# A change to a kernel

A Trainium2 kernel in Tile for eight cores. Each change is traced through the code before it is run; then its result is given, and at the end why.

## The inputs

From the reference program:

~~~python
kernel_name = 'mk_adj_ffn_d2_adj_r2_a02c66'
~~~

The reference program's inputs, by name, type and shape, before any split over the cores:

~~~text
x: bfloat16 [128, 64, 128]
adj: bfloat16 [128, 64, 64]
L0_gnn_W: bfloat16 [128, 128]
L0_gnn_a: bfloat16 [256, 1]
L0_ffn_Wr: bfloat16 [128, 8]
L0_ffn_W1s: bfloat16 [128, 512]
L0_ffn_b1s: bfloat16 [512]
L0_ffn_W2s: bfloat16 [512, 128]
L0_ffn_b2s: bfloat16 [128]
L0_ffn_W1p: bfloat16 [8, 128, 512]
L0_ffn_b1p: bfloat16 [8, 512]
L0_ffn_W2p: bfloat16 [8, 512, 128]
L0_ffn_b2p: bfloat16 [8, 128]
L1_gnn_W_t: bfloat16 [128, 128]
L1_gnn_b_t: bfloat16 [128]
L1_gnn_W_h: bfloat16 [128, 128]
L1_gnn_theta: bfloat16 [128, 128]
L1_ffn_Wg: bfloat16 [128, 8]
L1_ffn_bg: bfloat16 [8]
L1_ffn_W1: bfloat16 [8, 128, 256]
L1_ffn_b1: bfloat16 [8, 256]
L1_ffn_W2: bfloat16 [8, 256, 128]
L1_ffn_b2: bfloat16 [8, 128]
~~~

## The kernel

This version passes the check below.

~~~python
from contextlib import ExitStack
from concourse import mybir
from concourse.masks import make_identity
BF = mybir.dt.bfloat16
F32 = mybir.dt.float32
ACT = mybir.ActivationFunctionType
ALU = mybir.AluOpType
AX = mybir.AxisListType
ENG = mybir.EngineType
D = 128
GR = [(0, 2), (2, 4), (6, 2)]
TIE = 2.0 ** -20
def input_shard_spec():
    ax = ("core_a", "core_b", "hbm")
    return {"x": (ax, None, None), "adj": (ax, None, None)}
class Weaver:
    def __init__(self):
        self.flags = {}
        self.now = 0.0
    def set(self, flag, lat=0.0):
        self.flags[flag] = self.now + lat
    def run(self, streams):
        st = [[t, i, g, None] for i, (t, g) in enumerate(streams)]
        while st:
            ready = []
            for s in st:
                if s[3] is None:
                    ready.append((s[0], s[1], s))
                elif s[3] in self.flags:
                    ready.append((max(s[0], self.flags[s[3]]), s[1], s))
            assert ready, [s[3] for s in st]
            t, _, s = min(ready, key=lambda r: r[:2])
            self.now = max(self.now, t)
            s[3] = None
            try:
                y = next(s[2])
            except StopIteration:
                st.remove(s)
                continue
            if isinstance(y, str):
                s[0], s[3] = t, y
            else:
                s[0] = t + y
def kernel(tc, ins, outs):
    nc = tc.nc
    out = outs[0]
    with ExitStack() as es:
        cp = es.enter_context(tc.sbuf_pool(name="const", bufs=1))
        hp = es.enter_context(tc.sbuf_pool(name="hid", bufs=3))
        tp = es.enter_context(tc.sbuf_pool(name="tmp", bufs=3))
        pu = es.enter_context(tc.psum_pool(name="pu", bufs=2))
        pd = es.enter_context(tc.psum_pool(name="pd", bufs=2))
        pm = es.enter_context(tc.psum_pool(name="pm", bufs=2))
        es.enter_context(tc.manual_schedule(engines={ENG.PE, ENG.Activation, ENG.DVE, ENG.Pool, ENG.SP}))
        def cst(shape, dt, name):
            return cp.tile(shape, dt, name=name)
        def pmt(shape, dt):
            return pm.tile(shape, dt, name="mm")
        x_v = ins["x"].rearrange("(k b) t d -> (b t) k d", b=2)
        adj_v = ins["adj"].rearrange("(k b) i j -> (b i) k j", b=2)
        adj_b = ins["adj"].rearrange("(k b) i j -> b i k j", b=2)
        x_sb = cst([128, 8, D], BF, "x")
        adj_sb = cst([128, 8, 64], BF, "adj")
        A_bd = cst([128, 8, 128], BF, "Abd")
        W_sb = cst([128, D], BF, "W0")
        a_sb = cst([128, 2], BF, "a0")
        Wr_sb = cst([128, 8], BF, "Wr")
        b1raw = cst([52, 128], BF, "b1raw")
        b2cat = cst([9, D], BF, "b2cat")
        W1 = cst([128, 9, 512], BF, "W1")
        W2 = cst([128, 9, 4, D], BF, "W2")
        G3 = cst([128, 3, D], BF, "G3")
        bt = cst([1, D], BF, "bt")
        Wg_sb = cst([128, 8], BF, "Wg")
        bg = cst([1, 8], BF, "bg")
        b2r = cst([8, D], BF, "b2r")
        V1 = cst([128, 8, 256], BF, "V1")
        V2 = cst([128, 8, 2, D], BF, "V2")
        def ldx(eng, g):
            k0, n = GR[g]
            eng.dma_start(x_sb[:, k0:k0 + n, :], x_v[:, k0:k0 + n, :])
        def lda(eng, g):
            k0, n = GR[g]
            eng.dma_start(adj_sb[:, k0:k0 + n, :], adj_v[:, k0:k0 + n, :])
        ldx(nc.sync, 0)
        nc.scalar.dma_start(W_sb[:], ins["L0_gnn_W"][:, :])
        lda(nc.sync, 0)
        nc.scalar.dma_start(a_sb[:], ins["L0_gnn_a"].rearrange("(c f) o -> f (c o)", c=2))
        ldx(nc.sync, 1)
        nc.sync.dma_start(adj_sb[:, 2:8, :], adj_v[:, 2:8, :])
        nc.sync.dma_start(Wr_sb[:], ins["L0_ffn_Wr"][:, :])
        nc.sync.dma_start(b1raw[0:32, :], ins["L0_ffn_b1p"].rearrange("e (c f) -> (e c) f", c=4))
        nc.sync.dma_start(b1raw[32:36, :], ins["L0_ffn_b1s"].rearrange("(c f) -> c f", c=4))
        nc.sync.dma_start(b1raw[36:52, :], ins["L1_ffn_b1"].rearrange("e (c f) -> (e c) f", c=2))
        def lde(e):
            w1 = ins["L0_ffn_W1s"][:, :] if e == 8 else ins["L0_ffn_W1p"][e, :, :]
            w2 = ins["L0_ffn_W2s"] if e == 8 else ins["L0_ffn_W2p"][e, :, :]
            nc.sync.dma_start(W1[:, e, :], w1)
            nc.sync.dma_start(W2[:, e, :, :], w2.rearrange("(c f) d -> f c d", c=4))
        lde(0)
        lde(1)
        ldx(nc.sync, 2)
        for e in range(2, 9):
            lde(e)
        nc.sync.dma_start(b2cat[0:8, :], ins["L0_ffn_b2p"][:, :])
        nc.sync.dma_start(b2cat[8:9, :], ins["L0_ffn_b2s"].rearrange("(o d) -> o d", o=1))
        for i, nm in enumerate(["theta", "W_t", "W_h"]):
            nc.sync.dma_start(G3[:, i, :], ins["L1_gnn_" + nm][:, :])
        nc.sync.dma_start(bt[:], ins["L1_gnn_b_t"].rearrange("(o d) -> o d", o=1))
        nc.sync.dma_start(Wg_sb[:], ins["L1_ffn_Wg"][:, :])
        nc.sync.dma_start(bg[:], ins["L1_ffn_bg"].rearrange("(o d) -> o d", o=1))
        nc.sync.dma_start(b2r[:], ins["L1_ffn_b2"][:, :])
        nc.scalar.preload_act_table_set("natural_log_exp_and_others")
        ident = cst([128, 128], BF, "ident")
        make_identity(nc, ident[:])
        eps6 = cst([128, 1], F32, "eps6")
        nc.vector.memset(eps6[:], 1e-6)
        eps5 = cst([128, 1], F32, "eps5")
        nc.vector.memset(eps5[:], 1e-5)
        ones1 = cst([1, 128], BF, "ones1")
        nc.vector.memset(ones1[:], 1.0)
        onec = cst([128, 1], BF, "onec")
        nc.vector.memset(onec[:], 1.0)
        P_bd = cst([128, 8, 128], BF, "Pbd")
        nc.vector.memset(P_bd[:], 0.0)
        mhalf = cst([128, 8], F32, "mhalf")
        nc.gpsimd.memset(mhalf[:], -0.5)
        tie = cst([128, 8], F32, "tie")
        nc.gpsimd.iota(tie[:], pattern=[[1, 8]], base=0, channel_multiplier=0, allow_small_or_imprecise_dtypes=True)
        nc.gpsimd.tensor_scalar(tie[:], tie[:], -TIE, None, op0=ALU.mult)
        mT = [cst([9, 8, 128], BF, f"mT{i}") for i in range(2)]
        W = Weaver()
        b1T = cst([128, 52], F32, "b1T")
        wa = cst([128, 2, 64], BF, "wa")
        nWh = cst([128, D], BF, "nWh")
        bgt = cst([128, 8], F32, "bgt")
        AT = cst([128, 8, 128], BF, "AT")
        ladj = cst([128, 8, 64], F32, "ladj")
        xn = {}
        xT = {}
        for i in "abcd":
            xn[i] = cst([128, 8, D], BF, f"xn{i}")
            xT[i] = cst([128, 8, 128], BF, f"xT{i}")
        stt = cst([128, 4, 8, 6], F32, "stats")
        mvt = cst([128, 4, 8, 2], F32, "mv")
        rst = cst([128, 4, 8], F32, "rstd")
        x1 = cst([128, 8, D], F32, "x1")
        x2 = cst([128, 8, D], F32, "x2")
        x2m = cst([128, 8, D], F32, "x2m")
        x3 = cst([128, 8, D], F32, "x3")
        x4 = cst([128, 8, D], F32, "x4")
        yo = cst([128, 8, D], BF, "yo")
        def prep_wa():
            WT_ps = pmt([128, 128], BF)
            nc.tensor.transpose(WT_ps[:], W_sb[:], ident[:])
            WT = cst([128, 128], BF, "WT")
            nc.vector.tensor_copy(WT[:], WT_ps[:])
            wa_ps = pmt([128, 2], F32)
            nc.tensor.matmul(wa_ps[:], lhsT=WT[:], rhs=a_sb[:], start=True, stop=True)
            nc.vector.tensor_copy(wa[:], wa_ps[:].unsqueeze(2).to_broadcast([128, 2, 64]))
        def prep_b1():
            b1T_ps = pmt([128, 52], BF)
            nc.tensor.transpose(b1T_ps[:], b1raw[:], ident[0:52, 0:52])
            nc.vector.tensor_copy(b1T[:], b1T_ps[:])
        def layernorm(g, src, l, fast=False):
            k0, n = GR[g]
            s = slice(k0, k0 + n)
            li = "abcd".index(l)
            for k in range(k0, k0 + n):
                nc.vector.bn_stats(stt[:, li, k, :], src[:, k, :])
                yield 0.2
            for k in range(k0, k0 + n):
                nc.vector.bn_aggr(mvt[:, li, k, :], stt[:, li, k, :])
            rs = rst[:, li, s]
            if fast:
                yield 0.2 + 0.08 * n
                nc.scalar.activation(rs, mvt[:, li, s, 1], ACT.Ln, bias=eps5[:])
                nc.scalar.activation(rs, rs, ACT.Exp, scale=-0.5)
                yield 0.6
            else:
                nc.vector.tensor_scalar(rs, mvt[:, li, s, 1], 1e-5, None, op0=ALU.add)
                nc.gpsimd.tensor_tensor(rs, rs, mhalf[:, 0:n], op=ALU.pow)
                yield 0.7 + 0.25 * n
            for k in range(k0, k0 + n):
                eng = nc.vector if (g == 0 and fast and k % 2 == 0) else nc.gpsimd
                eng.tensor_scalar(xn[l][:, k, :], src[:, k, :], mvt[:, li, k, 0:1], rst[:, li, k:k + 1],
                                  op0=ALU.subtract, op1=ALU.mult)
            yield 0.4 if (g == 0 and fast) else 0.3 + 0.24 * n
            ps = pmt([128, n, 128], BF)
            for k in range(n):
                nc.tensor.transpose(ps[:, k, :], xn[l][:, k0 + k, :], ident[:])
            nc.vector.tensor_copy(xT[l][:, s, :], ps[:])
            yield 0.45 + 0.14 * n
        e_t = cst([128, 8, 64], F32, "e")
        mx = cst([128, 8], F32, "mx")
        sm = cst([128, 8], F32, "sm")
        wh = cst([128, 8, D], BF, "wh")
        pt = cst([128, 8, 128], BF, "pt")
        def bc(v, n, m):
            return v.unsqueeze(2).to_broadcast([128, n, m])
        def gnn0(g):
            k0, n = GR[g]
            s = slice(k0, k0 + n)
            if g == 0:
                prep_wa()
            yield from layernorm(g, x_sb, "a", fast=g < 2)
            if g < 2:
                sl = s if g == 0 else slice(k0, 8)
                nc.scalar.activation(ladj[:, sl, :], adj_sb[:, sl, :], ACT.Ln, bias=eps6[:], scale=1.0)
            xt = xT["a"]
            z = pmt([128, n, 64], F32)
            nc.tensor.matmul(z[0:64, :, :], lhsT=wa[:, 1, :], rhs=xt[:, s, 0:64], start=True, stop=False, skip_group_check=True)
            nc.tensor.matmul(z[64:128, :, :], lhsT=wa[:, 1, :], rhs=xt[:, s, 64:128], start=True, stop=False, skip_group_check=True)
            for k in range(n):
                nc.tensor.matmul(z[:, k, :], lhsT=xt[:, k0 + k, :], rhs=wa[:, 0, :], start=False, stop=(k == n - 1), skip_group_check=True)
            wh_ps = pmt([128, n, D], F32)
            for k in range(n):
                nc.tensor.matmul(wh_ps[:, k, :], lhsT=xt[:, k0 + k, :], rhs=W_sb[:], start=True, stop=True)
            e = e_t[:, s, :]
            nc.vector.tensor_scalar(e, z[:], 0.2, None, op0=ALU.mult)
            nc.vector.tensor_tensor(e, e, z[:], op=ALU.max)
            nc.vector.tensor_tensor(e, e, ladj[:, s, :], op=ALU.add)
            nc.vector.tensor_reduce(mx[:, s], e, axis=AX.X, op=ALU.max)
            nc.vector.tensor_tensor(e, e, bc(mx[:, s], n, 64), op=ALU.subtract)
            if g == 0:
                nc.scalar.copy(wh[:, s, :], wh_ps[:])
            else:
                nc.vector.tensor_copy(wh[:, s, :], wh_ps[:])
            yield 0.5 + 0.4 * n
            if g == 0:
                for b in range(2):
                    q = slice(64 * b, 64 * b + 64)
                    nc.scalar.activation(P_bd[q, s, q], e_t[q, s, :], ACT.Exp)
                yield 0.7
            else:
                nc.scalar.activation(e, e, ACT.Tanh, scale=-0.5)
                yield 0.5
                nc.gpsimd.tensor_scalar(e, e, 1.0, None, op0=ALU.add)
                yield 0.6
                nc.vector.reciprocal(e, e)
                yield 0.5
                for b in range(2):
                    q = slice(64 * b, 64 * b + 64)
                    nc.gpsimd.tensor_scalar(P_bd[q, s, q], e_t[q, s, :], 2.0, -1.0, op0=ALU.mult, op1=ALU.add)
                yield 0.6
            pt_ps = pmt([128, n, 128], BF)
            for k in range(n):
                nc.tensor.transpose(pt_ps[:, k, :], P_bd[:, k0 + k, :], ident[:])
            nc.vector.tensor_copy(pt[:, s, :], pt_ps[:])
            yield 0.45 + 0.14 * n
            s_ps = pmt([128, n], F32)
            for k in range(n):
                nc.tensor.matmul(s_ps[:, k:k + 1], lhsT=pt[:, k0 + k, :], rhs=onec[:], start=True, stop=True)
            o_ps = pmt([128, n, D], F32)
            for k in range(n):
                nc.tensor.matmul(o_ps[:, k, :], lhsT=pt[:, k0 + k, :], rhs=wh[:, k0 + k, :], start=True, stop=True)
            nc.vector.reciprocal(sm[:, s], s_ps[:])
            for k in range(n):
                nc.vector.scalar_tensor_tensor(x1[:, k0 + k, :], o_ps[:, k, :], sm[:, k0 + k:k0 + k + 1], x_sb[:, k0 + k, :], op0=ALU.mult, op1=ALU.add)
            yield 0.4 + 0.2 * n
            if g == 0:
                prep_b1()
            yield from layernorm(g, x1, "b", fast=g == 0)
            W.set(f"l0{g}")
            yield from router(g, 0, xT["b"], Wr_sb, tie)
        def adjnorm():
            yield "l00"
            nc.gpsimd.memset(A_bd[0:64, :, 64:128], 0.0)
            nc.gpsimd.memset(A_bd[64:128, :, 0:64], 0.0)
            for b in range(2):
                q = slice(b * 64, b * 64 + 64)
                nc.sync.dma_start(A_bd[q, :, q], adj_b[b])
            nc.gpsimd.memset(mT[0][:], 1.0)
            nc.sync.dma_start(V1[:], ins["L1_ffn_W1"].rearrange("e d f -> d e f"))
            nc.sync.dma_start(V2[:], ins["L1_ffn_W2"].rearrange("e (c f) d -> f e c d", c=2))
            yield "l01"
            yield 2.0
            nrm = cst([128, 8], F32, "nrm")
            nc.vector.tensor_reduce(nrm[:], A_bd[:], axis=AX.X, op=ALU.add)
            nc.vector.tensor_scalar(nrm[:], nrm[:], 1e-6, None, op0=ALU.add)
            nc.gpsimd.tensor_tensor(nrm[:], nrm[:], mhalf[:], op=ALU.pow)
            nc.gpsimd.tensor_tensor(A_bd[:], A_bd[:], bc(nrm[:], 8, 128), op=ALU.mult)
            nc.gpsimd.tensor_scalar(nWh[:], G3[:, 2, :], -1.0, None, op0=ALU.mult)
            yield 7.0
            for h in range(2):
                ps = pmt([128, 4, 128], BF)
                for k in range(4):
                    nc.tensor.transpose(ps[:, k, :], A_bd[:, h * 4 + k, :], ident[:])
                nc.vector.tensor_tensor(AT[:, h * 4:h * 4 + 4, :], ps[:], bc(nrm[:, h * 4:h * 4 + 4], 4, 128), op=ALU.mult)
                yield 1.0
            bg_ps = pmt([128, 8], F32)
            nc.tensor.matmul(bg_ps[:], lhsT=ones1[:], rhs=bg[:], start=True, stop=True)
            nc.vector.tensor_tensor(bgt[:], bg_ps[:], tie[:], op=ALU.add)
        lg = [cst([128, 8, 8], F32, f"lg{i}") for i in range(2)]
        m8 = [cst([128, 8, 8], F32, f"m8{i}") for i in range(2)]
        mk = [cst([128, 8, 8], F32, f"mk{i}") for i in range(2)]
        mkb = [cst([128, 8, 8], BF, f"mkb{i}") for i in range(2)]
        cc_t = cst([128, 8], F32, "cc")
        dd_t = cst([128, 8, 8], F32, "dd")
        def router(g, i, xt, Wsb, bias):
            k0, n = GR[g]
            s = slice(k0, k0 + n)
            ps = pmt([128, n, 8], F32)
            for k in range(n):
                nc.tensor.matmul(ps[:, k, :], lhsT=xt[:, k0 + k, :], rhs=Wsb[:], start=True, stop=True)
            l = lg[i][:, s, :]
            nc.vector.tensor_tensor(l, ps[:], bias[:].unsqueeze(1).to_broadcast([128, n, 8]), op=ALU.add)
            yield 0.3
            for k in range(k0, k0 + n):
                nc.vector.max(m8[i][:, k, :], lg[i][:, k, :])
            m = mk[i][:, s, :]
            m2 = m8[i][:, s, 1:2].to_broadcast([128, n, 8])
            nc.vector.tensor_tensor(m, l, m2, op=ALU.is_ge)
            yield 0.2
            if i == 0:
                nc.vector.tensor_tensor(cc_t[:, s], m8[i][:, s, 0], m8[i][:, s, 1], op=ALU.add)
                d = dd_t[:, s, :]
                nc.vector.scalar_tensor_tensor(d, bc(cc_t[:, s], n, 8), -0.5, l, op0=ALU.mult, op1=ALU.add)
                yield 0.3
                nc.scalar.activation(d, d, ACT.Tanh)
                yield 0.3
                nc.vector.tensor_scalar(d, d, 0.5, 0.5, op0=ALU.mult, op1=ALU.add)
                nc.vector.tensor_tensor(m, m, d, op=ALU.mult)
            W.set(f"mk{i}{g}")
            nc.gpsimd.tensor_copy(mkb[i][:, s, :], m)
            yield 0.8
            t_ps = pmt([8, n, 128], BF)
            for k in range(n):
                nc.tensor.transpose(t_ps[:, k, :], mkb[i][:, k0 + k, :], ident[:])
            nc.vector.tensor_copy(mT[i][0:8, s, :], t_ps[:])
            yield 0.4 + 0.14 * n
            W.set(f"mT{i}{g}")
        hts = {0: cst([128, 3, 4, 768], BF, "h0"), 1: cst([128, 3, 2, 768], BF, "h1")}
        def combine(layer, g, e, dn):
            k0, n = GR[g]
            s = slice(k0, k0 + n)
            if layer == 0 and e == 8:
                nc.vector.tensor_tensor(x2[:, s, :], dn[:], x2[:, s, :], op=ALU.add)
                W.set(f"x2{g}", 0.8)
                return
            if layer == 1 and e == 7:
                for k in range(n):
                    kk = k0 + k
                    nc.vector.scalar_tensor_tensor(yo[:, kk, :], dn[:, k, :], mk[1][:, kk, e:e + 1], x4[:, kk, :], op0=ALU.mult, op1=ALU.add)
                W.set(f"yo{g}", 0.8)
                return
            tmp = tp.tile([128, n, D], F32, name="tmp")
            nc.vector.tensor_tensor(tmp[:], dn[:], bc(mk[layer][:, s, e], n, D), op=ALU.mult)
            acc = x4 if layer else x2
            src = x1 if layer == 0 and e == 0 else acc
            nc.gpsimd.tensor_tensor(acc[:, s, :], src[:, s, :], tmp[:], op=ALU.add)
        def downs(layer, gs, e, h, hi):
            nch = 2 if layer else 4
            w2 = V2[:, e, :, :] if layer else W2[:, e, :, :]
            k0 = GR[gs[0]][0]
            for g in gs:
                g0, gn = GR[g]
                dn = pd.tile([128, gn, D], F32, name="dn")
                ex = layer == 0 and e == 8
                for k in range(gn):
                    t = slice((g0 - k0 + k) * 128, (g0 - k0 + k + 1) * 128)
                    for c in range(nch):
                        nc.tensor.matmul(dn[:, k, :], lhsT=h[:, hi, c, t], rhs=w2[:, c, :], start=(c == 0), stop=(c == nch - 1 and not ex))
                        last = k == gn - 1 and c == nch - 1
                        if c == nch - 1 and ex:
                            nc.tensor.matmul(dn[:, k, :], lhsT=mT[0][:, g0 + k, :], rhs=b2cat[:], start=False, stop=True)
                        if last:
                            combine(layer, g, e, dn)
                        yield
            return
        def main(steps):
            pend = None
            pn = 0
            cnt = [0, 0]
            for layer, gs, e, waits in steps:
                for f in waits:
                    if f not in W.flags and pend is not None:
                        for _ in pend:
                            pass
                        pend = None
                    yield f
                nch = 2 if layer else 4
                w1 = V1[:, e, :] if layer else W1[:, e, :]
                b0 = 36 + 2 * e if layer else 4 * e
                k0 = GR[gs[0]][0]
                n = sum(GR[g][1] for g in gs)
                T = n * 128
                h = hts[layer]
                hi = cnt[layer] % 3
                cnt[layer] += 1
                xf = xT["d" if layer else "b"][:, k0:k0 + n, :].rearrange("p k t -> p (k t)")
                for c in range(nch):
                    up = pu.tile([128, 1024], F32, name="up")
                    for t0 in range(0, T, 512):
                        t1 = min(T, t0 + 512)
                        nc.tensor.matmul(up[:, t0:t1], lhsT=w1[:, c * 128:(c + 1) * 128], rhs=xf[:, t0:t1], start=True, stop=True)
                    nc.scalar.activation(h[:, hi, c, 0:T], up[:, 0:T], ACT.Gelu, bias=b1T[:, b0 + c:b0 + c + 1], scale=1.0)
                    if pend is not None:
                        q = -(-pn // (nch - c)) if c < nch - 1 else pn
                        for _ in range(q):
                            next(pend, None)
                        pn -= q
                    yield 0.144 + T * 0.000833
                if pend is not None:
                    for _ in pend:
                        pass
                pend = downs(layer, gs, e, h, hi)
                pn = n * nch
                yield f"mk{layer}{gs[-1]}"
            for _ in pend:
                pass
        f_t = cst([128, 8, D], BF, "f")
        th_t = cst([128, 8, D], F32, "th")
        o_t = cst([128, 8, D], F32, "o")
        mn_t = cst([128, 8, D], F32, "mn")
        pre_t = cst([128, 8, D], F32, "pre")
        def gnn1(g):
            k0, n = GR[g]
            s = slice(k0, k0 + n)
            yield f"x2{g}"
            yield from layernorm(g, x2, "c")
            nc.gpsimd.tensor_scalar(x2m[:, s, :], x2[:, s, :], -2.0, None, op0=ALU.add)
            xt = xT["c"]
            f_ps = pmt([128, n, D], F32)
            for k in range(n):
                nc.tensor.matmul(f_ps[:, k, :], lhsT=xt[:, k0 + k, :], rhs=G3[:, 0, :], start=True, stop=True)
            nc.vector.tensor_copy(f_t[:, s, :], f_ps[:])
            yield 0.2
            t_ps = pmt([128, n, D], F32)
            for k in range(n):
                nc.tensor.matmul(t_ps[:, k, :], lhsT=xt[:, k0 + k, :], rhs=G3[:, 1, :], start=True, stop=False)
                nc.tensor.matmul(t_ps[:, k, :], lhsT=ones1[:], rhs=bt[:], start=False, stop=True)
            th = th_t[:, s, :]
            nc.scalar.activation(th, t_ps[:], ACT.Tanh, scale=0.5)
            yield 0.5 + 0.2 * n
            d_ps = pmt([128, n, D], F32)
            for k in range(n):
                nc.tensor.matmul(d_ps[:, k, :], lhsT=AT[:, k0 + k, :], rhs=f_t[:, k0 + k, :], start=True, stop=False)
                nc.tensor.matmul(d_ps[:, k, :], lhsT=xt[:, k0 + k, :], rhs=nWh[:], start=False, stop=True)
            th = th_t[:, s, :]
            nc.vector.scalar_tensor_tensor(th, th, 1.0, d_ps[:], op0=ALU.add, op1=ALU.mult)
            yield 0.3
            h_ps = pmt([128, n, D], F32)
            for k in range(n):
                nc.tensor.matmul(h_ps[:, k, :], lhsT=xt[:, k0 + k, :], rhs=G3[:, 2, :], start=True, stop=True)
            o = o_t[:, s, :]
            mn = mn_t[:, s, :]
            nc.vector.scalar_tensor_tensor(o, th, 0.5, h_ps[:], op0=ALU.mult, op1=ALU.add)
            yield 0.1
            nc.vector.tensor_scalar(mn, o, 0.0, 0.5, op0=ALU.min, op1=ALU.mult)
            yield 0.3 + 0.35 * n
            nc.scalar.activation(mn, mn, ACT.Tanh, scale=-1.0)
            nc.vector.scalar_tensor_tensor(pre_t[:, s, :], o, 0.0, x2m[:, s, :], op0=ALU.max, op1=ALU.add)
            yield 0.3 + 0.12 * n
            nc.vector.tensor_scalar(mn, mn, 1.0, None, op0=ALU.add)
            nc.vector.reciprocal(mn, mn)
            yield 0.1
            nc.vector.scalar_tensor_tensor(x3[:, s, :], mn, 2.0, pre_t[:, s, :], op0=ALU.mult, op1=ALU.add)
            yield 0.3
            yield from layernorm(g, x3, "d")
            W.set(f"l1{g}")
            yield from router(g, 1, xT["d"], Wg_sb, bgt)
            y_ps = pmt([128, n, D], F32)
            for k in range(n):
                nc.tensor.matmul(y_ps[:, k, :], lhsT=mT[1][0:8, k0 + k, :], rhs=b2r[:], start=True, stop=True)
            nc.vector.tensor_tensor(x4[:, s, :], y_ps[:], x3[:, s, :], op=ALU.add)
        out_v = out.rearrange("(r k b) t d -> (b t) r k d", r=8, b=2)
        def exchange(i, k0, n):
            every = cst([128, 8, n, D], BF, f"every{i}")
            ev = every[:].rearrange("p r k d -> p r (k d)")
            with tc.collective(replica_groups=[list(range(8))], shared_outs=[ev], sems=1) as cc:
                (recv,) = cc.sems
                inc = cc.remote_dma_broadcast_einops(ev, yo[:, k0:k0 + n, :].rearrange("p k d -> p (k d)"), remote_sem=recv, repeat="R p f -> S p R f")
                cc.wait_inc(recv, inc, acquire=[ev])
            for r in range(8):
                nc.sync.dma_start(out_v[:, r, k0:k0 + n, :], every[:, r, :, :])
        def ex01():
            yield "yo1"
            exchange(0, 0, 6)
        def ex2():
            yield "yo2"
            exchange(1, 6, 2)
        def mainstream():
            yield "l00"
            steps = [(0, [0], e, []) for e in range(4)]
            steps += [(0, [1], e, ["l01"] if e == 0 else []) for e in range(4)]
            steps += [(0, [0, 1], e, []) for e in range(4, 8)]
            steps += [(0, [0, 1], 8, ["mT00", "mT01"])]
            steps += [(0, [2], e, ["l02"] if e == 0 else ["mT02"] if e == 8 else []) for e in range(9)]
            steps += [(1, [0, 1], e, ["l10", "l11"] if e == 0 else []) for e in range(8)]
            steps += [(1, [2], e, ["l12"] if e == 0 else []) for e in range(8)]
            yield from main(steps)
        W.run([
            (0.0, gnn0(0)), (0.0, mainstream()), (0.5, gnn0(1)), (0.0, adjnorm()), (9.0, gnn0(2)),
            (0.0, gnn1(0)), (0.0, gnn1(1)), (0.0, gnn1(2)), (0.0, ex01()), (0.0, ex2()),
        ])
~~~

## The check

Each version is built for the chip and then run in the instruction-level simulator with its race detector on. The run must end, and the outputs must be finite and agree with the reference within bounds. A version can fail by a data race, a semaphore race, a deadlock, NaN or inf, wrong values, a read of memory that it has not written, or a refusal by the build. The simulator fills memory that was never written with NaN and refuses most reads of bytes that still belong to an earlier tile. Tile gives a tile its slot at its first write; tiles of one tag take their slots in the order in which the code first writes them, while other ready work may be reordered; a deadlock over slots is found when the kernel is built.

## Change 1, to the kernel above

~~~diff
--- before.py
+++ after.py
@@ -73,9 +73,10 @@
         bt = cst([1, D], BF, "bt")
         Wg_sb = cst([128, 8], BF, "Wg")
         bg = cst([1, 8], BF, "bg")
-        b2r = cst([8, D], BF, "b2r")
+        b2r = cst([9, D], BF, "b2r")
         V1 = cst([128, 8, 256], BF, "V1")
         V2 = cst([128, 8, 2, D], BF, "V2")
+        nc.gpsimd.memset(b2r[:], -1.0)
         def ldx(eng, g):
             k0, n = GR[g]
             eng.dma_start(x_sb[:, k0:k0 + n, :], x_v[:, k0:k0 + n, :])
@@ -109,7 +110,7 @@
         nc.sync.dma_start(bt[:], ins["L1_gnn_b_t"].rearrange("(o d) -> o d", o=1))
         nc.sync.dma_start(Wg_sb[:], ins["L1_ffn_Wg"][:, :])
         nc.sync.dma_start(bg[:], ins["L1_ffn_bg"].rearrange("(o d) -> o d", o=1))
-        nc.sync.dma_start(b2r[:], ins["L1_ffn_b2"][:, :])
+        nc.sync.dma_start(b2r[0:8, :], ins["L1_ffn_b2"][:, :])
         nc.scalar.preload_act_table_set("natural_log_exp_and_others")
         ident = cst([128, 128], BF, "ident")
         make_identity(nc, ident[:])
@@ -144,6 +145,7 @@
         stt = cst([128, 4, 8, 6], F32, "stats")
         mvt = cst([128, 4, 8, 2], F32, "mv")
         rst = cst([128, 4, 8], F32, "rstd")
+        nb = cst([128, 4, 8], F32, "nb")
         x1 = cst([128, 8, D], F32, "x1")
         x2 = cst([128, 8, D], F32, "x2")
         x2m = cst([128, 8, D], F32, "x2m")
@@ -162,35 +164,51 @@
             b1T_ps = pmt([128, 52], BF)
             nc.tensor.transpose(b1T_ps[:], b1raw[:], ident[0:52, 0:52])
             nc.vector.tensor_copy(b1T[:], b1T_ps[:])
-        def layernorm(g, src, l, fast=False):
-            k0, n = GR[g]
+        def layernorm(gs, src, l, fast=False, xeng=None):
+            k0 = GR[gs[0]][0]
+            n = sum(GR[g][1] for g in gs)
             s = slice(k0, k0 + n)
             li = "abcd".index(l)
+            xeng = xeng or "vvp"
             for k in range(k0, k0 + n):
                 nc.vector.bn_stats(stt[:, li, k, :], src[:, k, :])
                 yield 0.2
             for k in range(k0, k0 + n):
                 nc.vector.bn_aggr(mvt[:, li, k, :], stt[:, li, k, :])
+            yield 0.2 + 0.075 * n
             rs = rst[:, li, s]
             if fast:
-                yield 0.2 + 0.08 * n
                 nc.scalar.activation(rs, mvt[:, li, s, 1], ACT.Ln, bias=eps5[:])
                 nc.scalar.activation(rs, rs, ACT.Exp, scale=-0.5)
-                yield 0.6
+                yield 0.55
             else:
                 nc.vector.tensor_scalar(rs, mvt[:, li, s, 1], 1e-5, None, op0=ALU.add)
                 nc.gpsimd.tensor_tensor(rs, rs, mhalf[:, 0:n], op=ALU.pow)
-                yield 0.7 + 0.25 * n
+                yield 0.6 + 0.16 * n
+            if "a" in xeng:
+                nc.vector.scalar_tensor_tensor(nb[:, li, s], mvt[:, li, s, 0], -1.0, rs, op0=ALU.mult, op1=ALU.mult)
+                yield 0.2
+            cost = dict(v=0, p=0, a=0)
             for k in range(k0, k0 + n):
-                eng = nc.vector if (g == 0 and fast and k % 2 == 0) else nc.gpsimd
-                eng.tensor_scalar(xn[l][:, k, :], src[:, k, :], mvt[:, li, k, 0:1], rst[:, li, k:k + 1],
-                                  op0=ALU.subtract, op1=ALU.mult)
-            yield 0.4 if (g == 0 and fast) else 0.3 + 0.24 * n
-            ps = pmt([128, n, 128], BF)
-            for k in range(n):
-                nc.tensor.transpose(ps[:, k, :], xn[l][:, k0 + k, :], ident[:])
-            nc.vector.tensor_copy(xT[l][:, s, :], ps[:])
-            yield 0.45 + 0.14 * n
+                w = xeng[(k - k0) % len(xeng)]
+                cost[w] += dict(v=0.24, p=0.76, a=0.26)[w]
+                if w == "a":
+                    nc.scalar.activation(xn[l][:, k, :], src[:, k, :], ACT.Identity, scale=rst[:, li, k:k + 1], bias=nb[:, li, k:k + 1])
+                else:
+                    eng = nc.vector if w == "v" else nc.gpsimd
+                    eng.tensor_scalar(xn[l][:, k, :], src[:, k, :], mvt[:, li, k, 0:1], rst[:, li, k:k + 1],
+                                      op0=ALU.subtract, op1=ALU.mult)
+                if w == "v":
+                    yield 0.1
+            yield 0.2 + max(max(cost.values()) - 0.1 * n, 0)
+            for g in gs:
+                g0, gn = GR[g]
+                ps = pmt([128, gn, 128], BF)
+                for k in range(gn):
+                    nc.tensor.transpose(ps[:, k, :], xn[l][:, g0 + k, :], ident[:])
+                nc.vector.tensor_copy(xT[l][:, g0:g0 + gn, :], ps[:])
+                yield 0.05
+            yield 0.4 + 0.1 * n
         e_t = cst([128, 8, 64], F32, "e")
         mx = cst([128, 8], F32, "mx")
         sm = cst([128, 8], F32, "sm")
@@ -203,7 +221,7 @@
             s = slice(k0, k0 + n)
             if g == 0:
                 prep_wa()
-            yield from layernorm(g, x_sb, "a", fast=g < 2)
+            yield from layernorm([g], x_sb, "a", fast=g < 2, xeng=["v", "a", "vp"][g])
             if g < 2:
                 sl = s if g == 0 else slice(k0, 8)
                 nc.scalar.activation(ladj[:, sl, :], adj_sb[:, sl, :], ACT.Ln, bias=eps6[:], scale=1.0)
@@ -227,11 +245,11 @@
             else:
                 nc.vector.tensor_copy(wh[:, s, :], wh_ps[:])
             yield 0.5 + 0.4 * n
-            if g == 0:
+            if g < 2:
                 for b in range(2):
                     q = slice(64 * b, 64 * b + 64)
                     nc.scalar.activation(P_bd[q, s, q], e_t[q, s, :], ACT.Exp)
-                yield 0.7
+                yield 0.4 + 0.1 * n
             else:
                 nc.scalar.activation(e, e, ACT.Tanh, scale=-0.5)
                 yield 0.5
@@ -260,9 +278,9 @@
             yield 0.4 + 0.2 * n
             if g == 0:
                 prep_b1()
-            yield from layernorm(g, x1, "b", fast=g == 0)
+            yield from layernorm([g], x1, "b", fast=g == 0, xeng="v" if g == 0 else "vp")
             W.set(f"l0{g}")
-            yield from router(g, 0, xT["b"], Wr_sb, tie)
+            yield from router([g], 0, xT["b"], Wr_sb, tie)
         def adjnorm():
             yield "l00"
             nc.gpsimd.memset(A_bd[0:64, :, 64:128], 0.0)
@@ -270,7 +288,8 @@
             for b in range(2):
                 q = slice(b * 64, b * 64 + 64)
                 nc.sync.dma_start(A_bd[q, :, q], adj_b[b])
-            nc.gpsimd.memset(mT[0][:], 1.0)
+            for i in range(2):
+                nc.gpsimd.memset(mT[i][:], 1.0)
             nc.sync.dma_start(V1[:], ins["L1_ffn_W1"].rearrange("e d f -> d e f"))
             nc.sync.dma_start(V2[:], ins["L1_ffn_W2"].rearrange("e (c f) d -> f e c d", c=2))
             yield "l01"
@@ -297,8 +316,9 @@
         mkb = [cst([128, 8, 8], BF, f"mkb{i}") for i in range(2)]
         cc_t = cst([128, 8], F32, "cc")
         dd_t = cst([128, 8, 8], F32, "dd")
-        def router(g, i, xt, Wsb, bias):
-            k0, n = GR[g]
+        def router(gs, i, xt, Wsb, bias):
+            k0 = GR[gs[0]][0]
+            n = sum(GR[g][1] for g in gs)
             s = slice(k0, k0 + n)
             ps = pmt([128, n, 8], F32)
             for k in range(n):
@@ -321,7 +341,8 @@
                 yield 0.3
                 nc.vector.tensor_scalar(d, d, 0.5, 0.5, op0=ALU.mult, op1=ALU.add)
                 nc.vector.tensor_tensor(m, m, d, op=ALU.mult)
-            W.set(f"mk{i}{g}")
+            for g in gs:
+                W.set(f"mk{i}{g}")
             nc.gpsimd.tensor_copy(mkb[i][:, s, :], m)
             yield 0.8
             t_ps = pmt([8, n, 128], BF)
@@ -329,8 +350,14 @@
                 nc.tensor.transpose(t_ps[:, k, :], mkb[i][:, k0 + k, :], ident[:])
             nc.vector.tensor_copy(mT[i][0:8, s, :], t_ps[:])
             yield 0.4 + 0.14 * n
-            W.set(f"mT{i}{g}")
+            for g in gs:
+                W.set(f"mT{i}{g}")
         hts = {0: cst([128, 3, 4, 768], BF, "h0"), 1: cst([128, 3, 2, 768], BF, "h1")}
+        started = set()
+        def x4src(g):
+            first = g not in started
+            started.add(g)
+            return x3 if first else x4
         def combine(layer, g, e, dn):
             k0, n = GR[g]
             s = slice(k0, k0 + n)
@@ -344,10 +371,17 @@
                     nc.vector.scalar_tensor_tensor(yo[:, kk, :], dn[:, k, :], mk[1][:, kk, e:e + 1], x4[:, kk, :], op0=ALU.mult, op1=ALU.add)
                 W.set(f"yo{g}", 0.8)
                 return
+            if layer and g == 0 and e % 2:
+                for k in range(n):
+                    kk = k0 + k
+                    nc.vector.scalar_tensor_tensor(x4[:, kk, :], dn[:, k, :], mk[1][:, kk, e:e + 1], x4[:, kk, :], op0=ALU.mult, op1=ALU.add)
+                return
             tmp = tp.tile([128, n, D], F32, name="tmp")
             nc.vector.tensor_tensor(tmp[:], dn[:], bc(mk[layer][:, s, e], n, D), op=ALU.mult)
             acc = x4 if layer else x2
-            src = x1 if layer == 0 and e == 0 else acc
+            src = acc
+            if e == 0:
+                src = x1 if layer == 0 else x4src(g)
             nc.gpsimd.tensor_tensor(acc[:, s, :], src[:, s, :], tmp[:], op=ALU.add)
         def downs(layer, gs, e, h, hi):
             nch = 2 if layer else 4
@@ -412,58 +446,62 @@
         f_t = cst([128, 8, D], BF, "f")
         th_t = cst([128, 8, D], F32, "th")
         o_t = cst([128, 8, D], F32, "o")
-        mn_t = cst([128, 8, D], F32, "mn")
+        ex_t = cst([128, 8, D], F32, "ex")
         pre_t = cst([128, 8, D], F32, "pre")
-        def gnn1(g):
-            k0, n = GR[g]
-            s = slice(k0, k0 + n)
-            yield f"x2{g}"
-            yield from layernorm(g, x2, "c")
-            nc.gpsimd.tensor_scalar(x2m[:, s, :], x2[:, s, :], -2.0, None, op0=ALU.add)
+        def gnn1(gs):
+            k0 = GR[gs[0]][0]
+            n = sum(GR[g][1] for g in gs)
+            rng = [(g, GR[g][0], GR[g][1], slice(GR[g][0], GR[g][0] + GR[g][1])) for g in gs]
+            for g in gs:
+                yield f"x2{g}"
+            yield from layernorm(gs, x2, "c")
             xt = xT["c"]
-            f_ps = pmt([128, n, D], F32)
-            for k in range(n):
-                nc.tensor.matmul(f_ps[:, k, :], lhsT=xt[:, k0 + k, :], rhs=G3[:, 0, :], start=True, stop=True)
-            nc.vector.tensor_copy(f_t[:, s, :], f_ps[:])
+            for g, g0, gn, s in rng:
+                f_ps = pmt([128, gn, D], F32)
+                for k in range(gn):
+                    nc.tensor.matmul(f_ps[:, k, :], lhsT=xt[:, g0 + k, :], rhs=G3[:, 0, :], start=True, stop=True)
+                nc.vector.tensor_copy(f_t[:, s, :], f_ps[:])
+                yield 0.3 + 0.06 * gn
+            for g, g0, gn, s in rng:
+                t_ps = pmt([128, gn, D], F32)
+                for k in range(gn):
+                    nc.tensor.matmul(t_ps[:, k, :], lhsT=xt[:, g0 + k, :], rhs=G3[:, 1, :], start=True, stop=False)
+                    nc.tensor.matmul(t_ps[:, k, :], lhsT=ones1[:], rhs=bt[:], start=False, stop=True)
+                nc.scalar.activation(th_t[:, s, :], t_ps[:], ACT.Tanh, scale=0.5)
+                yield 0.3 + 0.12 * gn
+            for g, g0, gn, s in rng:
+                d_ps = pmt([128, gn, D], F32)
+                for k in range(gn):
+                    nc.tensor.matmul(d_ps[:, k, :], lhsT=AT[:, g0 + k, :], rhs=f_t[:, g0 + k, :], start=True, stop=False)
+                    nc.tensor.matmul(d_ps[:, k, :], lhsT=xt[:, g0 + k, :], rhs=nWh[:], start=False, stop=True)
+                th = th_t[:, s, :]
+                nc.vector.scalar_tensor_tensor(th, th, 1.0, d_ps[:], op0=ALU.add, op1=ALU.mult)
+                yield 0.3 + 0.12 * gn
+            for g, g0, gn, s in rng:
+                h_ps = pmt([128, gn, D], F32)
+                for k in range(gn):
+                    nc.tensor.matmul(h_ps[:, k, :], lhsT=xt[:, g0 + k, :], rhs=G3[:, 2, :], start=True, stop=True)
+                nc.vector.scalar_tensor_tensor(o_t[:, s, :], th_t[:, s, :], 0.5, h_ps[:], op0=ALU.mult, op1=ALU.add)
+                yield 0.3 + 0.12 * gn
+            sa = slice(k0, k0 + n)
+            yield 0.3
+            nc.scalar.activation(ex_t[:, sa, :], o_t[:, sa, :], ACT.Exp)
+            for g, g0, gn, s in rng:
+                nc.vector.scalar_tensor_tensor(pre_t[:, s, :], o_t[:, s, :], 0.0, x2[:, s, :], op0=ALU.max, op1=ALU.add)
+            yield 2.0 + 0.12 * n
+            for g, g0, gn, s in rng:
+                nc.vector.scalar_tensor_tensor(x3[:, s, :], ex_t[:, s, :], 1.0, pre_t[:, s, :], op0=ALU.min, op1=ALU.add)
+                yield 0.13 * gn
             yield 0.2
-            t_ps = pmt([128, n, D], F32)
-            for k in range(n):
-                nc.tensor.matmul(t_ps[:, k, :], lhsT=xt[:, k0 + k, :], rhs=G3[:, 1, :], start=True, stop=False)
-                nc.tensor.matmul(t_ps[:, k, :], lhsT=ones1[:], rhs=bt[:], start=False, stop=True)
-            th = th_t[:, s, :]
-            nc.scalar.activation(th, t_ps[:], ACT.Tanh, scale=0.5)
-            yield 0.5 + 0.2 * n
-            d_ps = pmt([128, n, D], F32)
-            for k in range(n):
-                nc.tensor.matmul(d_ps[:, k, :], lhsT=AT[:, k0 + k, :], rhs=f_t[:, k0 + k, :], start=True, stop=False)
-                nc.tensor.matmul(d_ps[:, k, :], lhsT=xt[:, k0 + k, :], rhs=nWh[:], start=False, stop=True)
-            th = th_t[:, s, :]
-            nc.vector.scalar_tensor_tensor(th, th, 1.0, d_ps[:], op0=ALU.add, op1=ALU.mult)
-            yield 0.3
-            h_ps = pmt([128, n, D], F32)
-            for k in range(n):
-                nc.tensor.matmul(h_ps[:, k, :], lhsT=xt[:, k0 + k, :], rhs=G3[:, 2, :], start=True, stop=True)
-            o = o_t[:, s, :]
-            mn = mn_t[:, s, :]
-            nc.vector.scalar_tensor_tensor(o, th, 0.5, h_ps[:], op0=ALU.mult, op1=ALU.add)
-            yield 0.1
-            nc.vector.tensor_scalar(mn, o, 0.0, 0.5, op0=ALU.min, op1=ALU.mult)
-            yield 0.3 + 0.35 * n
-            nc.scalar.activation(mn, mn, ACT.Tanh, scale=-1.0)
-            nc.vector.scalar_tensor_tensor(pre_t[:, s, :], o, 0.0, x2m[:, s, :], op0=ALU.max, op1=ALU.add)
-            yield 0.3 + 0.12 * n
-            nc.vector.tensor_scalar(mn, mn, 1.0, None, op0=ALU.add)
-            nc.vector.reciprocal(mn, mn)
-            yield 0.1
-            nc.vector.scalar_tensor_tensor(x3[:, s, :], mn, 2.0, pre_t[:, s, :], op0=ALU.mult, op1=ALU.add)
-            yield 0.3
-            yield from layernorm(g, x3, "d")
-            W.set(f"l1{g}")
-            yield from router(g, 1, xT["d"], Wg_sb, bgt)
-            y_ps = pmt([128, n, D], F32)
-            for k in range(n):
-                nc.tensor.matmul(y_ps[:, k, :], lhsT=mT[1][0:8, k0 + k, :], rhs=b2r[:], start=True, stop=True)
-            nc.vector.tensor_tensor(x4[:, s, :], y_ps[:], x3[:, s, :], op=ALU.add)
+            yield from layernorm(gs, x3, "d")
+            for g in gs:
+                W.set(f"l1{g}")
+            yield from router(gs, 1, xT["d"], Wg_sb, bgt)
+            for g, g0, gn, s in rng:
+                y_ps = pmt([128, gn, D], F32)
+                for k in range(gn):
+                    nc.tensor.matmul(y_ps[:, k, :], lhsT=mT[1][:, g0 + k, :], rhs=b2r[:], start=True, stop=True)
+                nc.vector.tensor_tensor(x4[:, s, :], y_ps[:], x4src(g)[:, s, :], op=ALU.add)
         out_v = out.rearrange("(r k b) t d -> (b t) r k d", r=8, b=2)
         def exchange(i, k0, n):
             every = cst([128, 8, n, D], BF, f"every{i}")
@@ -491,6 +529,6 @@
             steps += [(1, [2], e, ["l12"] if e == 0 else []) for e in range(8)]
             yield from main(steps)
         W.run([
-            (0.0, gnn0(0)), (0.0, mainstream()), (0.5, gnn0(1)), (0.0, adjnorm()), (9.0, gnn0(2)),
-            (0.0, gnn1(0)), (0.0, gnn1(1)), (0.0, gnn1(2)), (0.0, ex01()), (0.0, ex2()),
+            (0.0, gnn0(0)), (0.0, mainstream()), (0.5, gnn0(1)), (0.0, adjnorm()), (7.0, gnn0(2)),
+            (0.0, gnn1([0, 1])), (0.0, gnn1([2])), (0.0, ex01()), (0.0, ex2()),
         ])
~~~

### Trace

1. Hunks in order.
   - `b2r` grows from 8 to 9 partitions and gets a Pool memset of -1.0. Its DMA is narrowed to `b2r[0:8, :]`.
   - A new const tile `nb` [128,4,8] F32 is added.
   - `layernorm` takes a list of groups, an engine string and an ACT path. Transposes run per group through tag "mm".
   - `gnn0` uses the new calls, and group 1 gets the Exp path.
   - `adjnorm` memsets both `mT` tiles.
   - `router` takes a list of groups.
   - `x4src` and `started` are added. `combine` gains a fused odd-expert path for group 0 and a new source for e==0.
   - `mn_t` becomes `ex_t`. `gnn1` is batched, its ELU is rewritten and `x2m` is no longer used.
   - The stream list starts `gnn0(2)` at 7.0 and merges `gnn1(0)` with `gnn1(1)`.

2. `b2r`: does the memset race with the load? `nc.gpsimd.memset(b2r[:], -1.0)` covers partitions 0-8, and the later DMA on SP covers 0-7. Both touch the same tile and the memset is coded first, so Tile's tracking gives a write-after-write wait. Row 8 keeps -1.0, which bf16 holds exactly. The DMA source is [8,128], matching `b2r[0:8, :]`. The Pool memset depends on nothing, so SP cannot be stuck behind it for good.

3. `mT[1]` row 8: is it written before the matmul reads it? The old code read `mT[1][0:8, ...]`; the new code reads all 9 partitions. The loop `nc.gpsimd.memset(mT[i][:], 1.0)` runs when `adjnorm` passes "l00". The layer-1 router, which writes `mT[1][0:8, s, :]`, runs only after the "x2" flags, far later. For `mT[0]`, `router([0], ...)` yields 0.3 before any copy into `mT[0]`. `adjnorm`, ready at the flag's time, therefore runs first. Row 8 is 1.0 and rows 0-7 are overwritten afterwards.

4. ELU algebra: are the values kept? The old code made max(o,0) + x2 - 2 + 2/(1+tanh(-min(o,0)/2)). The last term equals 1 + exp(min(o,0)), so x3 = x2 + elu(o). The new code makes `pre = max(o,0) + x2` and `x3 = min(exp(o),1) + pre`, which is the old x3 plus 1. The constant is the same along a whole row, so mean subtraction in `layernorm(gs, x3, "d")` removes it. For x4, `mT[1][:, ...]` against 9 rows of `b2r` adds 1.0 × -1.0, so `y_ps` carries the -1. The books balance provided every x4 receives x3 once and y once. o is built from normalized rows and weights, so overflow of Exp is not expected.

5. `x4src`: can x3 be added twice, or x4 be read unwritten? Readers are the e==0 `combine` and the y add. The first call per group returns x3 and the second returns x4. Both calls happen as the code is emitted, in the same order as the writes to x4.
   - If combine comes first: x4 = x3 + tmp, then x4 = y + x4.
   - If the y add comes first: x4 = y + x3, then x4 += tmp.
   - Experts 1 to 6 come after e==0 in `main`, so their x4 exists.

6. Could the y add be emitted after the e==7 write of `yo`, losing y? For [0,1], `main` waits on "mk11" after e=0. The y add follows that flag by 0.8 + 0.4 + 0.84 = 2.04. Each later step has two chunks of 0.144 + 0.640, or 1.57, so seven steps give about 11. For group 2 the lag is 0.8 + 0.4 + 0.28 = 1.48, against seven steps of 0.71, about 5. The y add comes first in both.

7. `layernorm` by hand.
   - Group 0 uses "v", so both k run on DVE.
   - Group 1 uses "a" with k=2..5. `nb = mean * -1 * rstd` is written for slice 2:6 before ACT reads `nb[:, li, k:k + 1]`, and Identity gives x·rstd - mean·rstd. The Trainium skill's ScalarE page allows per-partition pointer operands for both scale and bias, and lists cheap functions such as identity as filler in every set.
   - Group 2 uses "vp".
   - The batched [0,1] call has n=6: "vvp" gives k=2 and k=5 to Pool, and `mhalf[:, 0:6]` fits in 8 columns.
   - Pool touches only SBUF operands here. `cost` has a key for each letter used.

8. PSUM: do the batched shapes fit a bank? The router's `ps` is 6·8·4 = 192 bytes. `t_ps` is 6·128·2 = 1536 bytes. The per-group F32 tiles reach 4·128·4 = 2048 bytes, exactly one bank. `pu` still takes four banks, `pd` two and `pm` two, eight in all. Every "mm" tile is filled and drained with no yield between, so interleaved streams cannot hold both slots while asking for a third.

9. Start at 7.0: does `gnn0(2)` read `ladj[:, 6:8]` before it exists? Group 1 writes `sl = slice(2, 8)` right after its first layernorm. Its time is 0.5 + 0.8 + 0.5 + 0.55 + 0.2 + 0.84 + 0.05 + 0.8 = 4.24, before 7.0. `wa` is emitted at 0.0. The group 1 Exp path writes only the diagonal blocks of `P_bd`; the rest is the early zero memset. Its input has the row maximum subtracted, so it is at most 0.

10. Flags: does anything wait on a name never set? The merged `gnn1` waits on "x20" then "x21", both set by e==8. It sets "l10" and "l11", and `router` sets mk and mT flags for each g. `main` waits on "l12" only after the [2] e=8 downs could set "x22": those are flushed when "l10" is missing, or drained in the next step. `adjnorm` emits `AT`, `nWh` and `bgt` within roughly ten units after "l01", while x2 needs all nine experts first.

11. Operands of the new DVE forms: `dn[:, k, :]` from PSUM with `mk` scalar and x4 from SBUF uses one PSUM tensor. `y_ps` with x3 or x4 likewise. The min-add reads two SBUF tensors, both starting at partition 0, so the different-quadrant hang does not arise. `x2m` is allocated but neither written nor read. Space grows by 128 bytes for `nb`; `ex_t` replaces `mn_t` at the same size.

12. Weighing: no fault survived. The riskiest new access is the ninth row of `mT[1]` and `b2r` carrying the -1 correction. It is closed by `nc.gpsimd.memset(mT[i][:], 1.0)` and `nc.gpsimd.memset(b2r[:], -1.0)`. Next is the x4 ordering, closed by `x4src`. What remains is numeric drift near routing ties, which should be small. The forecast is a pass.

Verdict before the run: it passes the check (chance of passing: 90 in 100).

### Result

The version passed the check.

## Why change 1 passed

A near version read memory that it had not written, or went out of bounds:

~~~text
concourse.bass_interp.WorkerFailure: Worker process crashed during simulation: 1 (exit code 1), 2 (exit code 1), 3 (exit code 1), 4 (exit code 1), 5 (exit code 1), 6 (exit code 1), 7 (exit code 1), 8 (exit code 1)
Worker 1 raised RuntimeError: Attempt to read data for sbuf tensor x4_215 (id: 54) accessed memory that's uninitialized
(The other workers' errors are in this exception's `raised`, and on stderr.)
~~~

From that version to this one:

~~~diff
--- before.py
+++ after.py
@@ -77,4 +77,5 @@
         V1 = cst([128, 8, 256], BF, "V1")
         V2 = cst([128, 8, 2, D], BF, "V2")
+        nc.gpsimd.memset(b2r[:], -1.0)
         def ldx(eng, g):
             k0, n = GR[g]
@@ -112,5 +113,4 @@
         nc.sync.dma_start(b2r[0:8, :], ins["L1_ffn_b2"][:, :])
         nc.scalar.preload_act_table_set("natural_log_exp_and_others")
-        nc.gpsimd.memset(b2r[:], -1.0)
         ident = cst([128, 128], BF, "ident")
         make_identity(nc, ident[:])
@@ -354,4 +354,9 @@
                 W.set(f"mT{i}{g}")
         hts = {0: cst([128, 3, 4, 768], BF, "h0"), 1: cst([128, 3, 2, 768], BF, "h1")}
+        started = set()
+        def x4src(g):
+            first = g not in started
+            started.add(g)
+            return x3 if first else x4
         def combine(layer, g, e, dn):
             k0, n = GR[g]
@@ -375,5 +380,7 @@
             nc.vector.tensor_tensor(tmp[:], dn[:], bc(mk[layer][:, s, e], n, D), op=ALU.mult)
             acc = x4 if layer else x2
-            src = x1 if layer == 0 and e == 0 else acc
+            src = acc
+            if e == 0:
+                src = x1 if layer == 0 else x4src(g)
             nc.gpsimd.tensor_tensor(acc[:, s, :], src[:, s, :], tmp[:], op=ALU.add)
         def downs(layer, gs, e, h, hi):
@@ -495,5 +502,5 @@
                 for k in range(gn):
                     nc.tensor.matmul(y_ps[:, k, :], lhsT=mT[1][:, g0 + k, :], rhs=b2r[:], start=True, stop=True)
-                nc.vector.tensor_tensor(x4[:, s, :], y_ps[:], x3[:, s, :], op=ALU.add)
+                nc.vector.tensor_tensor(x4[:, s, :], y_ps[:], x4src(g)[:, s, :], op=ALU.add)
         out_v = out.rearrange("(r k b) t d -> (b t) r k d", r=8, b=2)
         def exchange(i, k0, n):
~~~

The easiest place to break was the first addition into `x4` for a group. The layer-1 router sets "mk10" and "mk11" before it copies `mkb`. The y add follows 0.8 + 1.24 = 2.04 later. `main` waits only for "mk11". The router sets it 0.3 + 0.2 = 0.5 after "l11", and expert 0's two chunks end 2 × 0.784 = 1.57 after "l11", so expert 1 starts about 1.07 after the flag. Its first chunk at once advances expert 0's downs by ceil(12/2) = 6 pieces. Group 0 needs 4, so its `combine` with e == 0 is emitted before the y add.

In the near version that `combine` took `src = x1 if layer == 0 and e == 0 else acc`, with `acc` being `x4`, which nothing had written. The message says exactly that: sbuf tensor x4 uninitialized. It names no instruction; the e == 0 add for group 0 is the likely one. Had the read been allowed, the later y add, reading `x3`, would have overwritten the expert's term (not run).

The rule comes from the code: whichever contribution is emitted first must start from `x3`, the other from `x4`. `return x3 if first else x4` does this for either order, since both callers use `x4src(g)` and the call order is the emission order.

The near version also put the -1.0 memset of all of `b2r` after its load, which would have erased the biases (likely wrong values, not run). This version memsets first, then loads rows 0 to 7.

On a chip. No chip run of this version is shown, and a pass in the simulator leaves that open.

The trace in hindsight. The forecast was right. Step 5 decided it: it tried both orders of the e == 0 `combine` and the y add, and each gives x3 + y + tmp. It did not work out which order occurs; for group 0 the `combine` comes first. Step 6's margins recount correctly: 2.04 against about 11, and 1.48 against about 5. Step 2 closed the `b2r` order, the near version's other fault. Step 12 put the ninth row ahead of the `x4` order as the riskiest access, while the near run broke on `x4`. The result settles the doubt about drift near routing ties, for the inputs run.

To carry over. When a batched or re-timed producer shares an accumulator with another stream, work out which first write is emitted first, and check that the first starts from the base tensor and the second from the accumulator.
